# A change to a kernel

A Trainium2 kernel in Tile. Each change is traced through the code before it is run; then its result is given, and at the end why.

## The inputs

From the reference program:

~~~python
kernel_name = 'mk_macaron_d1_jaxref_r4_919c31'
_drawn_inputs = setup_inputs
def setup_inputs(seed: int=0):
    np.random.seed(seed)
    _w = jnp.asarray
    def _L0_attn_setup():
        import jax, jax.numpy as jnp
        import numpy as np
        THETA = 10000.0
        def _rope(x, cos, sin):
            xr = x.reshape(*x.shape[:-1], -1, 2)
            x0, x1 = (xr[..., 0], xr[..., 1])
            o0 = x0 * cos - x1 * sin
            o1 = x0 * sin + x1 * cos
            return jnp.stack([o0, o1], axis=-1).reshape(x.shape)
        key = jax.random.key(seed)
        ks = jax.random.split(key, 7)
        B, S, D = (4, 512, 256)
        sd = 1.0 / np.sqrt(D)
        return {'x': jax.random.normal(ks[0], (B, S, D), dtype=jnp.float32), 'wq_w': jax.random.normal(ks[1], (D, D), dtype=jnp.float32) * sd, 'wq_b': jax.random.normal(ks[2], (D,), dtype=jnp.float32) * 0.01, 'wk_w': jax.random.normal(ks[3], (D, D), dtype=jnp.float32) * sd, 'wk_b': jax.random.normal(ks[4], (D,), dtype=jnp.float32) * 0.01, 'wv_w': jax.random.normal(ks[5], (D, D), dtype=jnp.float32) * sd, 'wv_b': jax.random.normal(ks[6], (D,), dtype=jnp.float32) * 0.01}
    _L0_attn_in = _L0_attn_setup()
    def _L0_ffn_setup():
        import jax, jax.numpy as jnp
        import numpy as np
        DIM = 256
        HIDDEN = 768
        SCALE = 1.0 / 127.0
        def _dequant(w_int, dtype):
            return w_int.astype(dtype) * jnp.asarray(SCALE, dtype)
        key = jax.random.key(seed)
        k_x, k_g, k_u, k_d = jax.random.split(key, 4)
        x = jax.random.normal(k_x, (4, 512, DIM), dtype=jnp.float32)
        w_gate = jax.random.randint(k_g, (HIDDEN, DIM), -127, 128, dtype=jnp.int32)
        w_up = jax.random.randint(k_u, (HIDDEN, DIM), -127, 128, dtype=jnp.int32)
        w_down = jax.random.randint(k_d, (DIM, HIDDEN), -127, 128, dtype=jnp.int32)
        return {'x': x, 'w_gate': w_gate, 'w_up': w_up, 'w_down': w_down}
    _L0_ffn_in = _L0_ffn_setup()
    _d = {'L0_attn_x': _L0_attn_in['x'], 'L0_attn_wq_w': _L0_attn_in['wq_w'], 'L0_attn_wq_b': _L0_attn_in['wq_b'], 'L0_attn_wk_w': _L0_attn_in['wk_w'], 'L0_attn_wk_b': _L0_attn_in['wk_b'], 'L0_attn_wv_w': _L0_attn_in['wv_w'], 'L0_attn_wv_b': _L0_attn_in['wv_b'], 'L0_ffn_w_gate': _L0_ffn_in['w_gate'], 'L0_ffn_w_up': _L0_ffn_in['w_up'], 'L0_ffn_w_down': _L0_ffn_in['w_down']}
    _x0 = _d['L0_attn_x']
    _d['L0_attn_x'] = jax.random.normal(jax.random.fold_in(jax.random.key(seed), 1), (16, 512, 256), dtype=_x0.dtype)
    del _x0
    return _d
def setup_inputs(seed=0):
    import zlib
    import numpy as np
    out = dict(_drawn_inputs(seed))
    spreads = {}
    factors = {'L0_attn_wq_w': 22.76,
     'L0_attn_wq_b': 200.0,
     'L0_attn_wk_w': 22.744,
     'L0_attn_wk_b': 200.0,
     'L0_attn_wv_w': 22.726,
     'L0_attn_wv_b': 200.0}
    for name, (base, spread) in spreads.items():
        noise = np.random.default_rng([zlib.crc32(name.encode()), seed]).standard_normal(out[name].shape)
        drawn = base * np.exp(spread * noise) if base else spread * noise
        out[name] = jnp.asarray(drawn.astype(out[name].dtype))
    for name, factor in factors.items():
        out[name] = (out[name] * factor).astype(out[name].dtype)
    return out
~~~

## The kernel

This version passes the check below.

~~~python
from contextlib import ExitStack
import numpy as np
import concourse.bass as bass
import concourse.tile as tile
from concourse import mybir
from concourse.masks import make_identity
from concourse._compat import with_exitstack
F32 = mybir.dt.float32
F32R = mybir.dt.float32r
I32 = mybir.dt.int32
AF = mybir.ActivationFunctionType
ALU = mybir.AluOpType
AX = mybir.AxisListType
P = 128
Q = 32
NQ = P // Q
B, S, D = 16, 512, 256
HID = 768
NC = S // P
KD = D // P
NH = HID // P
EPS = 1e-5
WSCALE = 1.0 / 127.0
DOWN = 0.5 * WSCALE * WSCALE
QSCALE = 1.0 / 16.0
THETA = 10000.0
EXACT = 4096.0
LAG = 2
@with_exitstack
def macaron_kernel(ctx: ExitStack, tc: tile.TileContext, x, wq, wk, wv, bq, bk, bv, wg, wu, wd, cos, sin, out):
    nc = tc.nc
    const = ctx.enter_context(tc.tile_pool(name="const", bufs=1))
    stat = ctx.enter_context(tc.tile_pool(name="stat", bufs=3))
    scratch = ctx.enter_context(tc.tile_pool(name="scratch", bufs=2, space=bass.MemoryType.DRAM))
    ps_mm = ctx.enter_context(tc.tile_pool(name="ps_mm", bufs=4, space=bass.MemoryType.PSUM))
    ps_tr = ctx.enter_context(tc.tile_pool(name="ps_tr", bufs=2, space=bass.MemoryType.PSUM))
    ps_acc = ctx.enter_context(tc.tile_pool(name="ps_acc", bufs=2, space=bass.MemoryType.PSUM))
    xs = [const.tile([P, NC, D], F32, name=f"x{b}") for b in range(B)]
    wr = {
        "g": const.tile([P, KD, HID], F32R, name="wg_r"),
        "u": const.tile([P, KD, HID], F32R, name="wu_r"),
        "d": const.tile([P, NH, D], F32R, name="wd_r"),
    }
    wq_sb = const.tile([P, KD, 2, P], F32, name="wq_sb")
    wk_sb = const.tile([P, KD, 2, P], F32, name="wk_sb")
    wv_sb = const.tile([P, KD, D], F32, name="wv_sb")
    bq_sb = const.tile([P, 2], F32, name="bq_sb")
    bk_sb = const.tile([P, 2], F32, name="bk_sb")
    bv_sb = const.tile([P, D], F32, name="bv_sb")
    cos_sb = const.tile([P, S], F32, name="cos_sb")
    sin_sb = const.tile([P, S], F32, name="sin_sb")
    weights = {
        "g": wg.rearrange("(k p) h -> p k h", p=P),
        "u": wu.rearrange("(k p) h -> p k h", p=P),
        "d": wd.rearrange("(k p) d -> p k d", p=P),
    }
    def load_x(b):
        nc.sync.dma_start(out=xs[b], in_=x[b].rearrange("(p c) d -> p c d", c=NC))
    order = ExitStack()
    order.enter_context(tc.manual_schedule())
    stage = ExitStack()
    staged = stage.enter_context(tc.tile_pool(name="staged", bufs=1))
    wi = {w: staged.tile(list(wr[w].shape), I32, name=f"w{w}_i") for w in "gud"}
    load_x(0)
    for w in "gud":
        nc.sync.dma_start(out=wi[w], in_=weights[w])
    for b in range(1, 4):
        load_x(b)
    eps = const.tile([P, 1], F32, name="eps")
    nc.gpsimd.memset(eps, EPS)
    one = const.tile([P, 1], F32, name="one")
    nc.gpsimd.memset(one, 1.0)
    root = stat.tile([P, 1], F32, name="root", bufs=1)
    nc.scalar.activation(root, eps, AF.Sqrt)
    ident = const.tile([P, P], F32, name="ident")
    make_identity(nc, ident)
    stages = [(phase, b) for phase in range(3) for b in range(B)]
    class Norm:
        def __init__(self, i, pool):
            self.x = xs[stages[i][1]]
            self.mv = stat.tile([P, NC, 2], F32, name="mv")
            self.rstd = stat.tile([P, NC], F32, name="rstd")
            self.shift = stat.tile([P, NC], F32, name="shift")
            self.pool, self.z = pool, None
        def measure(self, tiles):
            found = []
            for c in tiles:
                found.append(stat.tile([P, 6], F32, name="st", bufs=4))
                nc.vector.bn_stats(found[-1], self.x[:, c, :])
            for c, st in zip(tiles, found):
                nc.vector.bn_aggr(self.mv[:, c, :], st)
        def root(self):
            nc.scalar.activation(self.rstd, self.mv[:, :, 1], AF.Sqrt, bias=eps, scale=1.0)
            nc.vector.reciprocal(self.rstd, self.rstd)
        def newton(self):
            rstd = self.rstd
            var = stat.tile([P, NC], F32, name="var")
            nc.gpsimd.tensor_scalar(var, self.mv[:, :, 1], EPS, None, ALU.add)
            nc.gpsimd.tensor_scalar(rstd.bitcast(I32), var.bitcast(I32), -0.5, float(0x5F3759DF), ALU.mult, ALU.add)
            for _ in range(3):
                t = stat.tile([P, NC], F32, name="newton")
                nc.gpsimd.tensor_tensor(t, rstd, rstd, ALU.mult)
                nc.gpsimd.tensor_tensor(t, t, var, ALU.mult)
                nc.gpsimd.tensor_scalar(t, t, -0.5, 1.5, ALU.mult, ALU.add)
                nc.gpsimd.tensor_tensor(rstd, rstd, t, ALU.mult)
        def shifts(self):
            nc.gpsimd.tensor_scalar(self.shift, self.mv[:, :, 0], -1.0, None, ALU.mult)
            nc.gpsimd.tensor_tensor(self.shift, self.shift, self.rstd, ALU.mult)
        def norm(self, tiles):
            if self.z is None:
                self.z = self.pool.tile([P, NC, D], F32, name="z", bufs=1)
            for c in tiles:
                nc.scalar.activation(
                    self.z[:, c, :],
                    self.x[:, c, :],
                    AF.Identity,
                    bias=self.shift[:, c : c + 1],
                    scale=self.rstd[:, c : c + 1],
                )
    def by_tile(t):
        return t.rearrange("p (a c j) -> p c a j", c=NC, j=Q)
    def tiled(t):
        return t.rearrange("p (c a j) -> p c a j", a=NQ, j=Q)
    TURNED = [P, NQ, KD, NC * Q]
    def turned_on_tensor(z, k):
        tr = ps_tr.tile([P, S], F32, name="tr")
        for c in range(NC):
            nc.tensor.transpose(tr[:, bass.ts(c, P)], z[:, c, bass.ts(k, P)], ident)
        return tr
    def chunk(t, k):
        return t[:, :, k, :].rearrange("p a (c j) -> p c a j", j=Q)
    first = Norm(0, staged)
    first.measure(range(NC))
    first.root()
    first.shifts()
    first.norm(range(NC))
    high0 = const.tile(TURNED, F32R, name="high0")
    low0 = const.tile(TURNED, F32R, name="low0")
    large = stat.tile([P, 3], F32, name="large", bufs=1)
    for n, w in enumerate("gud"):
        nc.vector.tensor_reduce(
            large[:, n : n + 1], wi[w], AX.XY, ALU.max, apply_absolute_value=True
        )
    turns = [turned_on_tensor(first.z, k) for k in range(KD)]
    nc.scalar.copy(wr["g"], wi["g"])
    for k, tr in enumerate(turns):
        nc.scalar.copy(chunk(high0, k), tiled(tr))
    nc.scalar.copy(wr["u"], wi["u"])
    over = stat.tile([P, 3], F32, name="over", bufs=1)
    nc.vector.tensor_scalar(over, large, EXACT, None, ALU.is_gt)
    count = ps_acc.tile([1, 3], F32, name="acc")
    nc.tensor.matmul(count, one, over, start=True, stop=True)
    def low(k):
        nc.vector.tensor_tensor(chunk(low0, k), tiled(turns[k]), chunk(high0.bitcast(F32), k), ALU.subtract)
    low(0)
    found = stat.tile([1, 1], F32, name="found", bufs=1)
    nc.vector.tensor_reduce(found, count, AX.X, ALU.add)
    flag = stat.tile([1, 1], I32, name="flag", bufs=1)
    nc.vector.tensor_copy(flag, found)
    low(1)
    nc.scalar.copy(wr["d"], wi["d"])
    order.close()
    general = nc.values_load(flag, min_val=0, max_val=3 * P)
    stage.close()
    def layers(exact, work, att):
        constants = [
            (wq_sb, wq.rearrange("(k p) t e -> p k t e", p=P)),
            (wk_sb, wk.rearrange("(k p) t e -> p k t e", p=P)),
            (wv_sb, wv.rearrange("(k p) e -> p k e", p=P)),
            (bq_sb, bq.rearrange("(i t) -> i t", t=2)),
            (bk_sb, bk.rearrange("(i t) -> i t", t=2)),
            (bv_sb, bv.rearrange("(o d) -> o d", o=1).to_broadcast([P, D])),
            (cos_sb, cos),
            (sin_sb, sin),
        ]
        def load(i):
            if i + 4 < B:
                load_x(i + 4)
            if i < len(constants):
                nc.sync.dma_start(out=constants[i][0], in_=constants[i][1])
            if i == len(constants):
                nc.gpsimd.tensor_scalar(wq_sb, wq_sb, QSCALE, None, ALU.mult)
                nc.gpsimd.tensor_scalar(bq_sb, bq_sb, QSCALE, None, ALU.mult)
        if exact:
            wf = wr
        else:
            wf = {}
            for w in "gud":
                whole = att.tile(list(wr[w].shape), I32, name=f"w{w}_w", bufs=1)
                nc.sync.dma_start(out=whole, in_=weights[w])
                wf[w] = whole.bitcast(F32)
                nc.vector.tensor_copy(wf[w], whole)
        def planes(source, pool, shape, name, bufs, engine, seen=lambda t: t):
            if not exact:
                whole = pool.tile(shape, F32, name=f"{name}_w", tag=f"{name}_h", bufs=bufs)
                nc.scalar.copy(seen(whole), source)
                return [whole], lambda: None
            high = pool.tile(shape, F32R, name=f"{name}_h", tag=f"{name}_h", bufs=bufs)
            nc.scalar.copy(seen(high), source)
            low = pool.tile(shape, F32R, name=f"{name}_l", tag=f"{name}_l", bufs=bufs)
            return [high, low], lambda: engine.tensor_tensor(
                seen(low), source, seen(high.bitcast(F32)), ALU.subtract
            )
        norms, ready = {}, {}
        def measure(i, tiles):
            if i < len(stages):
                if i not in norms:
                    norms[i] = Norm(i, work)
                norms[i].measure(tiles)
        def newton(i):
            if i < len(stages):
                norms[i].newton()
                norms[i].shifts()
        def norm(i, tiles):
            if i < len(stages):
                norms[i].norm(tiles)
        def moved(name, blocks, shape, bufs):
            spread = scratch.tile([P, NQ, shape[1] * shape[2] * shape[3] // NQ], F32, name=f"{name}_d")
            nc.sync.dma_start(out=spread, in_=blocks)
            into = work.tile(shape, F32, name=name, bufs=bufs)
            for q in range(NQ):
                nc.sync.dma_start(
                    out=into[q * Q : (q + 1) * Q].rearrange("p a k f -> p a (k f)"),
                    in_=spread[:, q, :].rearrange("(a i) f -> i a f", i=Q),
                )
            return into
        def turn(i):
            if i >= len(stages):
                return
            z = norms.pop(i).z.rearrange("p c (k q i) -> p c k q i", q=NQ, i=Q)
            blocks = work.tile([P, NQ, KD, NC, Q], F32, name="blocks", bufs=1)
            for k in range(KD):
                nc.vector.transpose(
                    blocks[:, :, k, :, :].rearrange("p q c j -> p c q j"), z[:, :, k, :, :]
                )
            ready[i] = moved("zT", blocks.rearrange("p q k c j -> p q (k c j)"), TURNED, 2)
        def split(i):
            if i < len(stages) and stages[i][0] != 1:
                ready[i], rest = planes(ready[i], work, TURNED, "zT", 2, nc.gpsimd)
                rest()
        def product(ps, weight, tiles, start, stop):
            for n, t in enumerate(tiles):
                nc.tensor.matmul(
                    ps, weight, t, start=start and n == 0, stop=stop and n == len(tiles) - 1
                )
        def finish(i, half, acc, last):
            _, b = stages[i]
            x_half = xs[b][:, 2 * half : 2 * half + 2, :]
            nc.vector.scalar_tensor_tensor(x_half, acc, DOWN, x_half, ALU.mult, ALU.add)
            if last:
                nc.sync.dma_start(
                    out=out[b].rearrange("(p c) d -> p c d", c=NC)[:, 2 * half : 2 * half + 2, :], in_=x_half
                )
        behind = []
        def down_step(n):
            while len(behind) > n:
                behind.pop(0)()
        def ffn(i, last, beside):
            zT = ready.pop(i)
            accs = []
            def down(h, tiles):
                if not accs:
                    accs.extend(ps_acc.tile([P, 2, D], F32, name="acc") for _ in range(NC // 2))
                halves = [range(NC)] if h < NH - 1 else [(0, 1), (2, 3)]
                for half, tiles_of in enumerate(halves):
                    for n, t in enumerate(tiles):
                        for c in tiles_of:
                            nc.tensor.matmul(
                                accs[c // 2][:, c % 2, :],
                                t[:, bass.ts(c, P)],
                                wf["d"][:, h, :],
                                start=h == 0 and n == 0 and c % 2 == 0,
                                stop=h == NH - 1 and n == len(tiles) - 1,
                                skip_group_check=True,
                            )
                    if h == NH - 1:
                        finish(i, half, accs[half], last)
            for h in range(NH):
                gate = ps_mm.tile([P, S], F32, name="mm")
                up = ps_mm.tile([P, S], F32, name="mm")
                for ps, w in ((gate, "g"), (up, "u")):
                    for k in range(KD):
                        product(ps, wf[w][:, k, bass.ts(h, P)], [t[:, :, k, :] for t in zT], k == 0, k == KD - 1)
                act = work.tile([P, S], F32, name="act", bufs=2)
                nc.scalar.activation(act, gate, AF.Silu, scale=WSCALE)
                hid = ps_tr.tile([P, S], F32, name="tr")
                nc.vector.tensor_tensor(hid, act, up, ALU.mult)
                down_step(LAG - 1)
                beside(h)
                tiles, rest = planes(by_tile(hid), work, [P, S], "hT", 5, nc.vector, tiled)
                rest()
                behind.append(lambda h=h, tiles=tiles: down(h, tiles))
                beside(h + 0.5)
        def steady(i, within=None):
            first = i == 2 * B
            split_at = {1: 4, 2 * B: 4, 2 * B + 1: 3}.get(i, 1)
            def beside(h):
                if h == 0:
                    if first:
                        measure(i + 2, range(NC))
                        newton(i + 2)
                    else:
                        measure(i + 3, (0, 1))
                    load(i)
                if h == 1 and first:
                    measure(i + 3, (0, 1))
                if h == split_at:
                    split(i + 1)
                if h == 2:
                    measure(i + 3, (2, 3))
                    newton(i + 3)
                    if i == 1:
                        norm(i + 2, range(NC))
                if h == 3 and first:
                    norm(i + 2, range(NC))
                if h == (4 if first else 3):
                    turn(i + 2)
                if h == 3.5 and within:
                    within()
                if h == 4 and not first:
                    norm(i + 3, (0, 1))
                if h == 5:
                    norm(i + 3, range(NC) if first else (2, 3))
            return beside
        def opening(h):
            if h == 0:
                load(0)
            elif h == 1:
                measure(2, range(NC))
                newton(2)
                norm(1, range(NC))
            elif h == 3:
                measure(3, range(NC))
                newton(3)
            elif h in (2.5, 3.5):
                k = int(h) - 2
                tr = turned_on_tensor(norms[1].z, k)
                if k == 0 and exact:
                    ready[1] = [work.tile(TURNED, F32R, name=f"zT_{n}", tag=f"zT_{n}") for n in "hl"]
                elif k == 0:
                    ready[1] = [work.tile(TURNED, F32, name="zT_w", tag="zT_h")]
                nc.scalar.copy(chunk(ready[1][0], k), tiled(tr))
                if exact:
                    high, low = ready[1]
                    nc.vector.tensor_tensor(chunk(low, k), tiled(tr), chunk(high.bitcast(F32), k), ALU.subtract)
            elif h == 4:
                norm(2, range(NC))
            elif h == 5:
                turn(2)
        def queries_keys(i):
            zT = ready[i]
            rotated = []
            for w, bias, name, tag in ((wq_sb, bq_sb, "q", "zT_h"), (wk_sb, bk_sb, "k", "zT_l")):
                pair = []
                for t in range(2):
                    ps = ps_mm.tile([P, S], F32, name="mm")
                    for k in range(KD):
                        nc.tensor.matmul(
                            ps, w[:, k, t, :], zT[:, :, k, :], start=(k == 0), stop=(k == KD - 1)
                        )
                    ts = []
                    for table, tname in ((cos_sb, "c"), (sin_sb, "s")):
                        r = work.tile([P, S], F32, name=f"r{t}{tname}", tag="rope", bufs=6 if exact else 4)
                        nc.vector.scalar_tensor_tensor(
                            r, ps, bias[:, t : t + 1], table, ALU.add, ALU.mult
                        )
                        ts.append(r)
                    pair.append(ts)
                (ec, es), (oc, os_) = pair
                rot = work.tile([P, 2, S], F32, name=f"{name}rot", tag=tag)
                nc.gpsimd.tensor_tensor(rot[:, 0, :], ec, os_, ALU.subtract)
                nc.gpsimd.tensor_tensor(rot[:, 1, :], es, oc, ALU.add)
                rotated.append(rot)
            return rotated
        def bank(a, name):
            pool, tag = (ps_acc, "acc") if a < 2 else (ps_tr, "tr")
            return pool.tile([P, D + 1], F32, name=name, tag=tag)
        def values(i, beside=lambda a: None):
            zT = ready.pop(i)
            v = att.tile([P, NC, D + 1], F32, name="v", tag="v", bufs=3)
            nc.gpsimd.memset(v[:, :, D : D + 1], 1.0)
            for a in range(NQ):
                ps = bank(a, "v_ps")[:, :D]
                for k in range(KD):
                    nc.tensor.matmul(ps, zT[:, a, k, :], wv_sb[:, k, :], start=(k == 0), stop=(k == KD - 1))
                nc.vector.tensor_tensor(v[:, a, :D], ps, bv_sb, ALU.add)
                beside(a)
            return v
        def probabilities(q, k):
            blocks = att.tile([P, NQ, NC, NQ, Q], F32, name="eblocks", bufs=1)
            waiting = []
            def turn_one():
                a, e = waiting.pop(0)
                nc.vector.transpose(
                    blocks[:, :, :, a, :].rearrange("p q t j -> p t q j"),
                    e.rearrange("p (t q i) -> p t q i", q=NQ, i=Q),
                )
            for a in range(NQ):
                ps = ps_mm.tile([P, S], F32, name="mm")
                for t in range(2):
                    nc.tensor.matmul(
                        ps, q[:, t, bass.ts(a, P)], k[:, t, :], start=(t == 0), stop=(t == 1)
                    )
                top = stat.tile([P, 1], F32, name="top", bufs=4)
                nc.vector.tensor_reduce(top, ps, AX.X, ALU.max, negate=True)
                e = work.tile([P, S], F32, name="e", tag="hT_h", bufs=5)
                nc.scalar.activation(e, ps, AF.Exp, bias=top, scale=1.0)
                if waiting:
                    turn_one()
                waiting.append((a, e))
            turn_one()
            return moved("eT", blocks.rearrange("p q t a j -> p q (t a j)"), [P, NC, NC, P], 2 if exact else 1)
        def weighted(b, eT, v, bank=bank):
            for c in range(NC):
                ps = bank(c, "o_ps")
                for j in range(NC):
                    nc.tensor.matmul(ps, eT[:, c, j, :], v[:, j, :], start=(j == 0), stop=(j == NC - 1))
                inv = stat.tile([P, 1], F32, name="inv", bufs=4)
                nc.vector.reciprocal(inv, ps[:, D : D + 1])
                nc.vector.scalar_tensor_tensor(
                    xs[b][:, c, :], ps[:, :D], inv, xs[b][:, c, :], ALU.mult, ALU.add
                )
        if exact:
            ready[0] = [high0, low0]
        else:
            whole = work.tile(TURNED, F32, name="whole", tag="zT_h")
            nc.vector.tensor_tensor(whole, high0.bitcast(F32), low0.bitcast(F32), ALU.add)
            ready[0] = [whole]
        measure(1, range(NC))
        newton(1)
        rotated = []
        for i in range(B):
            within = (lambda: rotated.extend(queries_keys(B))) if i == B - 1 else None
            ffn(i, False, opening if i == 0 else steady(i, within))
        down_step(0)
        turn(B + 2)
        before = None
        for b in range(B):
            i = B + b
            eT = probabilities(*rotated)
            if b == 0:
                v = values(i)
            else:
                norm(i + 2, range(NC))
            split(i + 1)
            here = (b, eT, v)
            if b + 1 < B:
                rotated = queries_keys(i + 1)
                def beside(a):
                    if a == 0:
                        measure(i + 3, (0, 1))
                    elif a == 2:
                        measure(i + 3, (2, 3))
                v = values(i + 1, beside)
            if b > 0:
                turn(i + 2)
            if b + 1 < B:
                newton(i + 3)
            if before:
                weighted(*before)
            before = here
        for i in range(2 * B, 3 * B):
            within = lambda: weighted(*before, bank=lambda c, name: bank(2, name))
            ffn(i, True, steady(i, within if i == 2 * B else None))
        down_step(0)
    with tc.If(general == 0) as arms:
        with tc.tile_pool(name="work", bufs=2) as work, tc.tile_pool(name="att", bufs=2) as att:
            with tc.manual_schedule():
                layers(True, work, att)
    with arms.Else():
        with tc.tile_pool(name="work", bufs=2) as work, tc.tile_pool(name="att", bufs=2) as att:
            with tc.manual_schedule():
                layers(False, work, att)
def _rope_tables():
    freq = np.float32(1.0) / np.float32(THETA) ** (np.arange(0, D, 2, dtype=np.float32) / np.float32(D))
    angle = freq[:, None] * np.arange(S, dtype=np.float32)[None, :]
    columns = np.arange(S).reshape(NQ, Q, NC).transpose(0, 2, 1).ravel()
    return [np.ascontiguousarray(f(angle)[:, columns], dtype=np.float32) for f in (np.cos, np.sin)]
def kernel(**inputs):
    import concourse.bacc as bacc
    from concourse.bass_utils import run_bass_kernel_spmd
    given = {k: np.asarray(v) for k, v in inputs.items()}
    def even_odd(w):
        return w.T.reshape(D, D // 2, 2).transpose(0, 2, 1)
    cos, sin = _rope_tables()
    laid = {
        "x": given["L0_attn_x"],
        "wq": even_odd(given["L0_attn_wq_w"]),
        "wk": even_odd(given["L0_attn_wk_w"]),
        "wv": given["L0_attn_wv_w"].T,
        "bq": given["L0_attn_wq_b"],
        "bk": given["L0_attn_wk_b"],
        "bv": given["L0_attn_wv_b"],
        "wg": given["L0_ffn_w_gate"].T,
        "wu": given["L0_ffn_w_up"].T,
        "wd": given["L0_ffn_w_down"].T,
        "cos": cos,
        "sin": sin,
    }
    nc = bacc.Bacc("TRN2", target_bir_lowering=False, num_devices=1)
    arrays, args = {}, []
    for name, a in laid.items():
        a = np.ascontiguousarray(a)
        arrays[f"in_{name}_dram"] = a
        args.append(
            nc.dram_tensor(f"in_{name}_dram", a.shape, mybir.dt.from_np(a.dtype), kind="ExternalInput").ap()
        )
    args.append(nc.dram_tensor("out_dram", (B, S, D), F32, kind="ExternalOutput").ap())
    with tile.TileContext(nc) as tc:
        macaron_kernel(tc, *args)
    r = run_bass_kernel_spmd(nc, [arrays], core_ids=[0])
    return r.results[0]["out_dram"]
~~~

## The check

Each version is built for the chip and then run in the instruction-level simulator with its race detector on. The run must end, and the outputs must be finite and agree with the reference within bounds. A version can fail by a data race, a semaphore race, a deadlock, NaN or inf, wrong values, a read of memory that it has not written, or a refusal by the build. The simulator fills memory that was never written with NaN and refuses most reads of bytes that still belong to an earlier tile. Tile gives a tile its slot at its first write; tiles of one tag take their slots in the order in which the code first writes them, while other ready work may be reordered; a deadlock over slots is found when the kernel is built.

## Change 1, to the kernel above

~~~diff
--- before.py
+++ after.py
@@ -62,8 +62,9 @@
     staged = stage.enter_context(tc.tile_pool(name="staged", bufs=1))
     wi = {w: staged.tile(list(wr[w].shape), I32, name=f"w{w}_i") for w in "gud"}
     load_x(0)
-    for w in "gud":
-        nc.sync.dma_start(out=wi[w], in_=weights[w])
+    parts = [("g", slice(0, KD)), ("u", slice(0, KD)), ("d", slice(0, NH // 2)), ("d", slice(NH // 2, NH))]
+    for w, part in parts:
+        nc.sync.dma_start(out=wi[w][:, part, :], in_=weights[w][:, part, :])
     for b in range(1, 4):
         load_x(b)
     eps = const.tile([P, 1], F32, name="eps")
@@ -72,15 +73,22 @@
     nc.gpsimd.memset(one, 1.0)
     root = stat.tile([P, 1], F32, name="root", bufs=1)
     nc.scalar.activation(root, eps, AF.Sqrt)
+    still = staged.tile([P, S], F32, name="still")
+    nc.gpsimd.memset(still, 0.0)
     ident = const.tile([P, P], F32, name="ident")
     make_identity(nc, ident)
+    def idle(columns):
+        ps = ps_mm.tile([P, S], F32, name="mm")
+        nc.tensor.matmul(ps[:, :columns], ident, still[:, :columns], start=True, stop=True)
+    for _ in range(5):
+        idle(S)
     stages = [(phase, b) for phase in range(3) for b in range(B)]
     class Norm:
-        def __init__(self, i, pool):
+        def __init__(self, i, pool, own=""):
             self.x = xs[stages[i][1]]
-            self.mv = stat.tile([P, NC, 2], F32, name="mv")
-            self.rstd = stat.tile([P, NC], F32, name="rstd")
-            self.shift = stat.tile([P, NC], F32, name="shift")
+            self.mv = stat.tile([P, NC, 2], F32, name=f"mv{own}", bufs=1 if own else 3)
+            self.rstd = stat.tile([P, NC], F32, name=f"rstd{own}", bufs=1 if own else 3)
+            self.shift = stat.tile([P, NC], F32, name=f"shift{own}", bufs=1 if own else 3)
             self.pool, self.z = pool, None
         def measure(self, tiles):
             found = []
@@ -122,10 +130,12 @@
     def tiled(t):
         return t.rearrange("p (c a j) -> p c a j", a=NQ, j=Q)
     TURNED = [P, NQ, KD, NC * Q]
-    def turned_on_tensor(z, k):
+    def turned_on_tensor(z, k, fill=0):
         tr = ps_tr.tile([P, S], F32, name="tr")
         for c in range(NC):
             nc.tensor.transpose(tr[:, bass.ts(c, P)], z[:, c, bass.ts(k, P)], ident)
+            if fill:
+                idle(fill)
         return tr
     def chunk(t, k):
         return t[:, :, k, :].rearrange("p a (c j) -> p c a j", j=Q)
@@ -136,31 +146,33 @@
     first.norm(range(NC))
     high0 = const.tile(TURNED, F32R, name="high0")
     low0 = const.tile(TURNED, F32R, name="low0")
-    large = stat.tile([P, 3], F32, name="large", bufs=1)
-    for n, w in enumerate("gud"):
+    large = stat.tile([P, len(parts)], F32, name="large", bufs=1)
+    for n, (w, part) in enumerate(parts):
         nc.vector.tensor_reduce(
-            large[:, n : n + 1], wi[w], AX.XY, ALU.max, apply_absolute_value=True
+            large[:, n : n + 1], wi[w][:, part, :], AX.XY, ALU.max, apply_absolute_value=True
         )
-    turns = [turned_on_tensor(first.z, k) for k in range(KD)]
-    nc.scalar.copy(wr["g"], wi["g"])
+    turns = [turned_on_tensor(first.z, k, P if k == 0 else 0) for k in range(KD)]
+    idle(S)
+    idle(S)
+    nc.gpsimd.tensor_copy(wr["g"], wi["g"])
+    nc.scalar.activation(root, eps, AF.Silu)
     for k, tr in enumerate(turns):
         nc.scalar.copy(chunk(high0, k), tiled(tr))
     nc.scalar.copy(wr["u"], wi["u"])
-    over = stat.tile([P, 3], F32, name="over", bufs=1)
+    over = stat.tile([P, len(parts)], F32, name="over", bufs=1)
     nc.vector.tensor_scalar(over, large, EXACT, None, ALU.is_gt)
-    count = ps_acc.tile([1, 3], F32, name="acc")
+    count = ps_acc.tile([1, len(parts)], F32, name="acc")
     nc.tensor.matmul(count, one, over, start=True, stop=True)
-    def low(k):
-        nc.vector.tensor_tensor(chunk(low0, k), tiled(turns[k]), chunk(high0.bitcast(F32), k), ALU.subtract)
-    low(0)
-    found = stat.tile([1, 1], F32, name="found", bufs=1)
-    nc.vector.tensor_reduce(found, count, AX.X, ALU.add)
     flag = stat.tile([1, 1], I32, name="flag", bufs=1)
-    nc.vector.tensor_copy(flag, found)
-    low(1)
+    with nc.allow_low_precision(reason="a count of at most 4 * P"):
+        nc.vector.tensor_reduce(flag, count, AX.X, ALU.add)
+    for k, tr in enumerate(turns):
+        nc.vector.tensor_tensor(chunk(low0, k), tiled(tr), chunk(high0.bitcast(F32), k), ALU.subtract)
     nc.scalar.copy(wr["d"], wi["d"])
+    second = Norm(1, None, "1")
+    second.measure(range(NC))
     order.close()
-    general = nc.values_load(flag, min_val=0, max_val=3 * P)
+    general = nc.values_load(flag, min_val=0, max_val=len(parts) * P)
     stage.close()
     def layers(exact, work, att):
         constants = [
@@ -201,7 +213,7 @@
             return [high, low], lambda: engine.tensor_tensor(
                 seen(low), source, seen(high.bitcast(F32)), ALU.subtract
             )
-        norms, ready = {}, {}
+        norms, ready = {1: second}, {}
         def measure(i, tiles):
             if i < len(stages):
                 if i not in norms:
@@ -332,8 +344,10 @@
             elif h == 3:
                 measure(3, range(NC))
                 newton(3)
-            elif h in (2.5, 3.5):
-                k = int(h) - 2
+            elif h == 5:
+                turn(2)
+            if h in (3.5, 4):
+                k = int(2 * h) - 7
                 tr = turned_on_tensor(norms[1].z, k)
                 if k == 0 and exact:
                     ready[1] = [work.tile(TURNED, F32R, name=f"zT_{n}", tag=f"zT_{n}") for n in "hl"]
@@ -343,10 +357,8 @@
                 if exact:
                     high, low = ready[1]
                     nc.vector.tensor_tensor(chunk(low, k), tiled(tr), chunk(high.bitcast(F32), k), ALU.subtract)
-            elif h == 4:
+            if h == 4:
                 norm(2, range(NC))
-            elif h == 5:
-                turn(2)
         def queries_keys(i):
             zT = ready[i]
             rotated = []
@@ -426,7 +438,7 @@
             whole = work.tile(TURNED, F32, name="whole", tag="zT_h")
             nc.vector.tensor_tensor(whole, high0.bitcast(F32), low0.bitcast(F32), ALU.add)
             ready[0] = [whole]
-        measure(1, range(NC))
+        second.pool, second.z = work, None
         newton(1)
         rotated = []
         for i in range(B):
~~~

### Trace

1. The hunks, in order.
- Weight DMAs: four parts instead of three; `wi["d"]` arrives as rows 0..2 and 3..5.
- `still` ([P,512] F32 in `staged`), `idle(columns)` writing a `ps_mm` tile of tag "mm", and five calls of it.
- `Norm` gains `own`, giving stat names "mv1", "rstd1", "shift1" with `bufs=1`.
- `turned_on_tensor` gains `fill`.
- `large`, `over` and `count` grow from 3 to 4 columns; `wr["g"]` is cast on GpSimd; a Silu is written into `root`; `flag` is reduced directly; `low(k)` becomes a loop; `second` is measured before the branch.
- `max_val` becomes 512.
- `norms` starts as `{1: second}`, and `measure(1)` is removed.
- `opening`: the Tensor turns of stage 1 move from h = 2.5, 3.5 to h = 3.5, 4.

2. Weight parts. "g" and "u" use `slice(0, 2)`, the full KD. "d" uses 0..3 and 3..6, the full NH of 6. Every row of each `wi` tile is written. The reduces read `wi[w][:, part, :]` with `AX.XY`: [P,2,768] twice, then [P,3,256] twice, into `large[:, 0..3]`. All four columns are written before `over` reads them. `nc.scalar.copy(wr["d"], wi["d"])` depends on both halves through the tile's accesses. This closes.

3. Idle matmuls. Is every operand written? `ident` comes from `make_identity` and `still` from a memset, both emitted before the first `idle`. Output [128,512] F32 is 2 KiB, one bank; with `columns=P` it is 128 columns of both the tile and `still`. Slots: five tiles on four "mm" banks, so tile 5 reuses tile 1's bank. Tile 1's only accessor is an earlier matmul on the same engine, so its release needs nothing later. Within `turned_on_tensor(first.z, 0, P)` four more alternate with transposes, and two of 512 columns follow, 11 in all. The Trainium skill says matmuls start and complete in program order, so writes to one bank land in issue order. The later `gate` and `up` groups start with `start=True`, so the zeros left there are overwritten. The transposes write `ps_tr` banks, which an idle's `start` does not reach. No fault.

4. Lifetime of `still`. It sits in `staged`, closed by `stage.close()`, after which the arms' pools reuse those bytes. Could an arm call `idle`? The only arm caller is `turned_on_tensor(norms[1].z, k)`, with `fill=0`, and `if fill:` skips it. Closed.

5. `nc.gpsimd.tensor_copy(wr["g"], wi["g"])`. Both operands are SBUF, so the bar on GpSimd touching PSUM does not apply. The output dtype is F32R, so the value is cast when it is written, and integers up to 127 are exact. Pool order is memsets, identity, `first.shifts()`, then this copy; it waits only for the "g" DMA, and nothing that the "g" DMA needs is behind it. No cycle.

6. Silu into `root`. It overwrites the earlier Sqrt output; nothing reads either value, and both writes are on ScalarE in the same tile, which Tile tracks. `eps` is written. `first.root()` precedes it, and later copies are filler functions. Harmless.

7. The count. `one` [P,1] against `over` [P,4] gives [1,4], matching `count`. `tensor_reduce(flag, count, AX.X, ALU.add)` takes one PSUM input and writes I32 to SBUF. An integer sum could meet the builder's low-precision check; `with nc.allow_low_precision(reason=...)` encloses exactly that call. The Trainium skill gives VectorE fp32 arithmetic internally, and the sum is at most 512, exact; for these weights it is 0. `max_val=len(parts) * P` is 512 and matches. The `found` scalar is gone and no remaining line reads it; `found` in `Norm.measure` is a local list.

8. The low parts. `tiled(tr)` is in PSUM and `high0` in SBUF: one PSUM input. `high0` chunks are written earlier by ScalarE. Two "tr" tiles fill the two banks, and neither is reused before these reads. On DVE `flag` now waits for PE's count, which follows the transposes and idles on PE; those wait on ScalarE, Pool and the first reads of x, never on the low parts. Acyclic.

9. `second`. `Norm(1, None, "1")` reads `xs[1]`, loaded by `for b in range(1, 4): load_x(b)`. `measure(range(NC))` takes four "st" tiles; the first norm's four were released by their `bn_aggr`. It writes `mv1[:, 0..3, :]`. The pool `None` is not touched by `measure`.
In `layers`, `second.pool, second.z = work, None` precedes `newton(1)`, so `newton` reads `mv1` and writes `rstd1`, then `shifts` writes `shift1`. Would the Else arm reuse the exact arm's `z`, whose pool has closed? The reset to `None` makes `norm` allocate a new one. Would it see an exhausted dictionary? `norms` is built anew per call. `rstd1` and `shift1` have their first write inside an arm, but each is the only tile of its tag, in a pool open around both arms, and each arm writes before reading.

10. Other stat slots. Stage 0 uses "mv" slot 1; stages 2, 3 and 4 follow. Stage 1 no longer takes one, so the rotation of three has less pressure. Closed.

11. `opening` by hand. h = 0: load. h = 1: measure(2), newton(2), norm(1), so z1 takes the single "z" slot. h = 3: measure(3), newton(3). h = 3.5: `int(7.0) - 7` is 0. h = 4: `int(8) - 7` is 1, then `norm(2)`. h = 5: turn(2).
Does norm(2) ask for the "z" slot before z1 is read? The transposes of k = 1 stand above `if h == 4: norm(2, ...)`, so every reader of z1 is emitted first. `ready[1]` is created at k = 0 before k = 1 uses it, and both chunks are complete before `ffn(1)` pops it.

12. The "tr" banks at h = 4. `beside(4)` runs while `hid` of h = 4 is still unread, unlike the old half steps. Order of the tag: hid3, tr(k=0) at 3.5, hid4, tr(k=1) at 4, hid5. hid4 needs hid3 free: read by `planes` and `rest()` before `beside(3.5)`. tr(k=1) needs tr(k=0) free: its ScalarE copy, and in the exact arm its DVE subtraction, were emitted at 3.5. hid5 needs hid4 free: its readers follow `beside(4)` but precede h = 5. At most two are live, the count of banks. In the Else arm the ScalarE copy alone releases it. No deadlock, and the banks differ, so PE and DVE/ScalarE do not collide there.

13. Space, in bytes per partition, exact arm. Const 104064. Work: z 4096, blocks 4096, zT 8192, zT_h 8192, zT_l 8192, act 4096, hT_h and hT_l 20480, rope 12288, eT 16384, total 86016. Att: v 12384 and eblocks 8192, total 20576. Stat about 1024 before. The sum is 211680. The change adds three 32-byte tiles and drops `found`: +64, 211744 against about 208 KiB. It fits, by about 1.2 KiB. While `staged` is open the total is far smaller. PSUM remains 4 + 2 + 2 = 8 banks.

14. Weighing. No step met a fault. The riskiest new access is tr(k=1) at h = 4 beside a live `hid`, closed by the copy and subtraction of tr(k=0) emitted at 3.5. Next is the I32 reduce, closed by its `allow_low_precision` block. The forecast is that the version passes.

Verdict before the run: it passes the check (chance of passing: 90 in 100).

### Result

The version passed the check.

## Why change 1 passed

A near version deadlocked:

~~~text
DeadlockException: Deadlock detected!
  line 521, in kernel: with tile.TileContext(nc) as tc:
~~~

From that version to this one:

~~~diff
--- before.py
+++ after.py
@@ -439,5 +439,5 @@
             nc.vector.tensor_tensor(whole, high0.bitcast(F32), low0.bitcast(F32), ALU.add)
             ready[0] = [whole]
-        second.pool = work
+        second.pool, second.z = work, None
         newton(1)
         rotated = []
~~~

`second` is made once, before the branch, and both calls of `layers` put the same object into `norms = {1: second}`. In the first call `norm(1, range(NC))` stores in `second.z` a tile of that arm's `work` pool, and that pool is closed when the arm ends. `layers(False, work, att)` then meets the same object, and `if self.z is None:` decides whether it takes a tile from its own pool. The line `second.pool, second.z = work, None` makes that test true in each arm, so each `z` belongs to an open pool.

The near version had only `second.pool = work`. There the Else arm skipped the allocation, and its activations wrote the tile of the closed pool. The message is `Deadlock detected!` at the `with tile.TileContext(nc) as tc:` line and names no instructions; likely these late writes made a cycle with the old tile's release, which depends on all its accessors. Only that line differs, so the result pins it.

The rule comes from the code and the near run: a tile handle kept in an object outside both arms should not be used once its pool has closed. The turn at h = 4 also holds: the readers of the earlier `tr` stand at h = 3.5, so two banks are enough.

On a chip. No chip run of this version is shown, and a pass in the simulator leaves that open.

The trace in hindsight. Step 9 decided it: it asked whether the Else arm would reuse the exact arm's `z` and closed that with the reset to `None`, the very line the near version lacks. It did not name deadlock as the outcome. The recount agrees: 5 + 4 + 2 = 11 idle tiles; 104064 + 86016 + 20576 + 1024 = 211680 bytes, then 211744, leaving about 1,200 of about 208 KiB. Step 14 ranks the `tr` tile of k = 1 as riskiest and leaves the reset out, although the near run shows it was the line that mattered. The result settles for the builder and simulator the doubts on the I32 reduce, the F32R cast on GpSimd and the `tr` slots.

To carry over. When an object built before a two-arm branch lazily caches a tile, check that each arm clears the cached handle before use, because the first arm's pool is already closed when the second arm is traced.
